# A change to a kernel

A Trainium2 kernel in Tile. Each change is traced through the code before it is run; then its result is given, and at the end why.

## The kernel

This version passes the check below.

~~~python
import math
from contextlib import ExitStack
import concourse.bass as bass
import concourse.tile as tile
from concourse import mybir
from concourse.masks import make_identity
from concourse._compat import with_exitstack
F16 = mybir.dt.float16
F32 = mybir.dt.float32
AF = mybir.ActivationFunctionType
ALU = mybir.AluOpType
AX = mybir.AxisListType
PSUM = bass.MemoryType.PSUM
DRAM = bass.MemoryType.DRAM
P = 128
XS = 1.0
WS = 256.0
KS = 64.0
QS = 16.0
PS = 4096.0
VS = 64.0
START = """
    load1 wkv x0 load0 x1 lw1 w1 load2 make0 a1 make2 proj0 load3 a1 a0 make1 norm0 a0 make3 turn0 lwq2
    proj1 load4 norm1 a1 a1 turn1 proj2 load5 a1 make4 a1 norm2 lwq0 a0 a0 proj3 make5 load7 norm3 a0
    turn2 wq0 turn3 proj4 a1 make7 a0 norm4 turn4 proj5 norm5 wq2 a1 a0 turn5 proj7 a0 norm7 turn7 make6
    qproj0 proj6 norm6 qproj1 qnorm0 qnorm1 turn6 qturn0 qturn1
"""
@with_exitstack
def tile_decoder(ctx: ExitStack, tc: tile.TileContext, x, cx, Wq1, bq1, Wk1, bk1, Wv1, bv1,
                 Wq, Wk, Wv, Wo, qnw, knw, rw, rb, eb, out):
    nc = tc.nc
    B, S, E = x.shape
    L = cx.shape[1]
    D1, H1 = Wq1.shape[1:]
    G1 = Wk1.shape[2]
    J1 = H1 // G1
    NC = E // P
    KVH = Wk.shape[1] // P
    G = Wq.shape[1] // Wk.shape[1]
    NQ = S // P
    NF = L // P
    REM = L - NF * P
    NT = NF + NQ + 1
    NPAIR = (NT + 1) // 2
    TL = NF // 2
    NEX = rw.shape[0]
    assert NF % 2 == 0 and NQ == 2 and 0 < REM < P and NC == 4 and G == 4 and NT == 15
    M1 = D1 * G1
    const = ctx.enter_context(tc.tile_pool(name="const", bufs=1))
    p1 = ctx.enter_context(tc.tile_pool(name="p1", bufs=1))
    p2 = ctx.enter_context(tc.tile_pool(name="p2", bufs=2))
    pst = ctx.enter_context(tc.tile_pool(name="pst", bufs=3))
    pkv = ctx.enter_context(tc.tile_pool(name="pkv", bufs=3))
    pS = ctx.enter_context(tc.tile_pool(name="pS", bufs=8))
    pP = ctx.enter_context(tc.tile_pool(name="pP", bufs=5))
    dr = ctx.enter_context(tc.tile_pool(name="dr", bufs=1, space=DRAM))
    psu = ctx.enter_context(tc.tile_pool(name="psu", bufs=6, space=PSUM))
    psm = ctx.enter_context(tc.tile_pool(name="psm", bufs=1, space=PSUM))
    psv = ctx.enter_context(tc.tile_pool(name="psv", bufs=1, space=PSUM))
    def tps(name):
        return psu.tile([P, 512], F32, tag="u", name=name)
    def split(dst_h, dst_l, src, scale, eng=None):
        nc.scalar.activation(dst_h, src, AF.Copy, scale=scale)
        if scale == 1.0:
            (eng or nc.vector).tensor_tensor(dst_l, src, dst_h, ALU.subtract)
        else:
            nc.vector.scalar_tensor_tensor(dst_l, src, scale, dst_h, ALU.mult, ALU.subtract)
    ident = const.tile([P, P], F32, name="ident")
    make_identity(nc, ident)
    lnps = const.tile([P, 1], F32, name="lnps")
    nc.gpsimd.memset(lnps, math.log(PS))
    mhalf = const.tile([P, 8], F32, name="mhalf")
    nc.gpsimd.memset(mhalf, -0.5)
    wb = const.tile([P, P], F32, name="wb")
    wb2 = p2.tile([P, P], F32, tag="kn", name="wb2", bufs=2)
    nc.sync.dma_start(out=wb, in_=qnw.rearrange("(o d) -> o d", o=1).broadcast_to([P, P]))
    nc.sync.dma_start(out=wb2, in_=knw.rearrange("(o d) -> o d", o=1).broadcast_to([P, P]))
    nc.vector.scalar_tensor_tensor(wb, wb, KS / math.sqrt(P), wb2, ALU.mult, ALU.mult)
    y = [[const.tile([P, E], F32, name=f"y_{b}_{i}") for i in range(NQ)] for b in range(B)]
    done = set()
    U = KVH * B
    def eng(k):
        return nc.gpsimd if k else nc.vector
    W1 = p1.tile([P, 2, NC, 3 * M1], F16, tag="w1", name="W1")
    b1 = p1.tile([P, 3 * M1], F32, tag="b1", name="b1")
    st = {}
    def prep1_load():
        for c in range(0, NC, 2):
            st[c] = pS.tile([P, 2, D1 * H1], F32, tag="S", name=f"w1q_{c}")
            nc.sync.dma_start(out=st[c], in_=Wq1[c * P:(c + 2) * P].rearrange("(c p) d h -> p c (d h)", p=P))
        st[-1] = pS.tile([P, 2, NC, M1], F32, tag="S", name="w1kv")
        nc.sync.dma_start(out=st[-1][:, 0], in_=Wk1.rearrange("(c p) d h -> p c (d h)", p=P))
        nc.sync.dma_start(out=st[-1][:, 1], in_=Wv1.rearrange("(c p) d h -> p c (d h)", p=P))
        st[-2] = bqt = p2.tile([P, D1 * H1], F32, tag="qn", name="bqt", bufs=1)
        nc.sync.dma_start(out=bqt, in_=bq1.rearrange("(o d) h -> o (d h)", o=1).broadcast_to([P, D1 * H1]))
        nc.sync.dma_start(out=b1[:, M1:2 * M1], in_=bk1.rearrange("(o d) h -> o (d h)", o=1).broadcast_to([P, M1]))
        nc.sync.dma_start(out=b1[:, 2 * M1:], in_=bv1.rearrange("(o d) h -> o (d h)", o=1).broadcast_to([P, M1]))
    def prep1():
        bqt = st[-2]
        done.add("w1")
        for c in range(0, NC, 2):
            wf = p2.tile([P, 2, M1], F32, tag="w1f", name=f"w1f_{c}", bufs=1)
            nc.vector.tensor_reduce(wf, st[c].rearrange("p c (m j) -> p c m j", j=J1), AX.X, ALU.add)
            split(W1[:, 0, c:c + 2, 0:M1], W1[:, 1, c:c + 2, 0:M1], wf, WS)
        for j in range(2):
            o = (1 + j) * M1
            split(W1[:, 0, :, o:o + M1], W1[:, 1, :, o:o + M1], st[-1][:, j], WS)
        nc.vector.tensor_reduce(b1[:, 0:M1], bqt.rearrange("p (m j) -> p m j", j=J1), AX.X, ALU.add)
    def layernorm(dst, src, name, eng=None):
        st = p2.tile([P, 6], F32, tag="bnst", name=f"bnst_{name}")
        nc.vector.bn_stats(st, src)
        mv = p2.tile([P, 2], F32, tag="bnmv", name=f"bnmv_{name}")
        nc.vector.bn_aggr(mv, st)
        nc.vector.tensor_scalar(mv[:, 1:2], mv[:, 1:2], 1e-5, None, ALU.add)
        rs = p2.tile([P, 1], F32, tag="bnrs", name=f"bnrs_{name}")
        nc.gpsimd.tensor_tensor(rs, mv[:, 1:2], mhalf[:, 0:1], ALU.pow)
        (eng or nc.vector).tensor_scalar(dst, src, mv[:, 0:1], rs, ALU.subtract, ALU.mult)
    def stage1(b, i):
        n = f"{b}_{i}"
        xt = p2.tile([P, E], F32, tag="xt", name=f"xt_{n}")
        nc.sync.dma_start(out=xt, in_=x[b, i * P:(i + 1) * P, :])
        yield
        tp = tps(f"x1tp_{n}")
        for c in range(NC):
            nc.tensor.transpose(tp[:, c * P:(c + 1) * P], xt[:, c * P:(c + 1) * P], ident)
        xT = p1.tile([P, 2, NC * P], F16, tag="xT", name=f"xT_{n}")
        split(xT[:, 0, :], xT[:, 1, :], tp, XS)
        yield
        assert "w1" in done
        ps = psu.tile([P, 512], F32, tag="u", name=f"p1_{n}")
        mm3(ps[:, :3 * M1], [(xT[:, 0, c * P:(c + 1) * P], xT[:, 1, c * P:(c + 1) * P],
                              W1[:, 0, c, :], W1[:, 1, c, :]) for c in range(NC)])
        if b == 0:
            big = pP.tile([P, 1024], F32, tag="P", name=f"big_{n}")
            qkv = big[:, 0:3 * M1].rearrange("p (a m) -> p a m", a=3)
        else:
            qkv = p1.tile([P, 3, M1], F32, tag="qkv", name=f"qkv_{n}")
        nc.vector.scalar_tensor_tensor(qkv.rearrange("p a m -> p (a m)"), ps[:, :3 * M1], 1.0 / (XS * WS), b1,
                                       ALU.mult, ALU.add)
        yield
        qv = qkv[:, 0, :].rearrange("p (d g) -> p d g", g=G1)
        kv = qkv[:, 1, :].rearrange("p (d g) -> p d g", g=G1)
        vv = qkv[:, 2, :].rearrange("p (e g) -> p g e", g=G1)
        DH = D1 // 2
        if b == 0:
            sc = big[:, 384:640].rearrange("p (d e) -> p d e", d=D1)
            ot = big[:, 640:768].rearrange("p (d g) -> p d g", d=D1)
            mx = big[:, 768:816].rearrange("p (a d) -> p a d", a=3)
        else:
            sc = p1.tile([P, D1, D1], F32, tag="sc", name=f"sc_{n}")
            mx = p1.tile([P, 3, D1], F32, tag="mx1", name=f"mx_{n}")
            ot = p1.tile([P, D1, G1], F32, tag="ot", name=f"ot_{n}")
        for k in range(2):
            dd = slice(k * DH, (k + 1) * DH)
            pr = pS.tile([P, DH, D1, G1], F32, tag="S", name=f"pr_{n}_{k}")
            sh = [P, DH, D1, G1]
            eng(b > 0 or k > 0).tensor_tensor(pr, qv[:, dd].unsqueeze(2).broadcast_to(sh), kv.unsqueeze(1).broadcast_to(sh), ALU.mult)
            nc.vector.tensor_reduce(sc[:, dd], pr, AX.X, ALU.add)
            yield
        nc.vector.tensor_reduce(mx[:, 0, :], sc, AX.X, ALU.max)
        nc.vector.tensor_tensor(sc, sc, mx[:, 0, :].unsqueeze(2).broadcast_to([P, D1, D1]), ALU.subtract)
        nc.scalar.activation(sc, sc, AF.Exp, scale=1.0 / math.sqrt(D1))
        nc.vector.tensor_reduce(mx[:, 1, :], sc, AX.X, ALU.add)
        nc.vector.reciprocal(mx[:, 2, :], mx[:, 1, :])
        yield
        for k in range(2):
            dd = slice(k * DH, (k + 1) * DH)
            pr = pS.tile([P, DH, G1, D1], F32, tag="S", name=f"pr2_{n}_{k}")
            sh = [P, DH, G1, D1]
            eng(b > 0 or k > 0).tensor_tensor(pr, sc[:, dd].unsqueeze(2).broadcast_to(sh), vv.unsqueeze(1).broadcast_to(sh), ALU.mult)
            nc.vector.tensor_reduce(ot[:, dd], pr, AX.X, ALU.add)
            yield
        nc.vector.tensor_tensor(ot, ot, mx[:, 2, :].unsqueeze(2).broadcast_to([P, D1, G1]), ALU.mult)
        nc.vector.tensor_tensor(xt.rearrange("p (m j) -> p m j", j=J1), xt.rearrange("p (m j) -> p m j", j=J1),
                                ot.rearrange("p d g -> p (d g)").unsqueeze(2).broadcast_to([P, M1, J1]), ALU.add)
        layernorm(y[b][i], xt, f"1_{n}")
        done.add(("x1", b, i))
        yield
    def mm3(dst, quads, start=True, stop=True, skip=False):
        n = len(quads)
        for k, (ah, al, bh, bl) in enumerate(quads):
            nc.tensor.matmul(dst, ah, bh, start=start and k == 0, stop=False, skip_group_check=skip)
            nc.tensor.matmul(dst, ah, bl, start=False, stop=False, skip_group_check=skip)
            nc.tensor.matmul(dst, al, bh, start=False, stop=stop and k == n - 1, skip_group_check=skip)
    Wt = {}
    def wprep_kv(h):
        s = pst.tile([P, NC, 2 * P], F32, tag="st", name=f"st_kv_{h}")
        nc.sync.dma_start(out=s[:, :, 0:P], in_=Wk[:, h * P:(h + 1) * P].rearrange("(c p) d -> p c d", p=P))
        nc.sync.dma_start(out=s[:, :, P:], in_=Wv[:, h * P:(h + 1) * P].rearrange("(c p) d -> p c d", p=P))
        w = Wt["kv", h] = p2.tile([P, 2, NC, 2 * P], F16, tag="wkv", name=f"wkv_{h}")
        split(w[:, 0], w[:, 1], s, WS)
    def wload_q(h, a):
        s = Wt["sq", h, a] = pst.tile([P, 2, G * P], F32, tag="st", name=f"st_q_{h}_{a}")
        nc.sync.dma_start(out=s, in_=Wq[a * P:(a + 2) * P, h * G * P:(h + 1) * G * P].rearrange("(c p) d -> p c d", p=P))
    def wprep_q(h, a):
        if ("sq", h, a) not in Wt:
            wload_q(h, a)
        if a == 0:
            Wt["q", h] = p1.tile([P, 2, NC, G * P], F16, tag="wq", name=f"wq_{h}")
        w, s = Wt["q", h], Wt["sq", h, a]
        split(w[:, 0, a:a + 2], w[:, 1, a:a + 2], s, WS)
    def wprep_o(h):
        w = p1.tile([P, 2, G, E], F16, tag="wo", name=f"wo_{h}")
        Wt["o", h] = w
        for a in range(0, G, 2):
            s = pst.tile([P, 2, E], F32, tag="st", name=f"st_o_{h}_{a}")
            r0 = (h * G + a) * P
            nc.sync.dma_start(out=s, in_=Wo[r0:r0 + 2 * P, :].rearrange("(c p) d -> p c d", p=P))
            split(w[:, 0, a:a + 2], w[:, 1, a:a + 2], s, WS)
    kvd = [[dr.tile([P, 2 * 2 * NC * P], F16, name=f"kvd_{b}_{p}") for p in range(NPAIR)] for b in range(B)]
    kvt = {}
    RW = 2 * NC * P
    def nk(t):
        return REM if t == NT - 1 else P
    def kview(tile_, t):
        o = (t % 2) * 2 * NC * P
        return tile_[:, o:o + 2 * NC * P].rearrange("p (l c k) -> p l c k", l=2, c=NC)[:, :, :, :nk(t)]
    def tiles_of(p):
        return [t for t in (2 * p, 2 * p + 1) if t < NT]
    src = {}
    def kv_load(u, p):
        h, b = divmod(u, B)
        if h > 0:
            kt = kvt[u, p] = pkv.tile([P, 2 * 2 * NC * P], F16, tag="kv", name=f"kv_{u}_{p}")
        w = RW if p == NPAIR - 1 else 2 * 2 * NC * P
        if h > 0:
            nc.sync.dma_start(out=kt[:, :w], in_=kvd[b][p][:, :w])
            return
        if p == TL:
            return
        s = (pS if u == 0 else pst).tile([P, 2, E], F32, tag="S" if u == 0 else "st", name=f"cst_{b}_{p}")
        src[b, p] = s
        if p == NPAIR - 1:
            nc.sync.dma_start(out=s[:REM, 0, :], in_=cx[b, NF * P:, :])
        else:
            nc.sync.dma_start(out=s, in_=cx[b, 2 * p * P:(2 * p + 2) * P, :].rearrange("(t p) e -> p t e", p=P))
    def kv_make(u, p):
        h, b = divmod(u, B)
        if h > 0:
            return
        kt = kvt[u, p] = pkv.tile([P, 2 * 2 * NC * P], F16, tag="kv", name=f"kv_{u}_{p}")
        assert p != TL or {("x1", b, 0), ("x1", b, 1)} <= done
        if u == 0 and p in (0, TL):
            for t in tiles_of(p):
                k = nk(t)
                tp = tps(f"kvtp_{b}_{t}")
                for c in range(NC):
                    sc = y[b][t - NF][:, c * P:(c + 1) * P] if p == TL else src[b, p][:k, t % 2, c * P:(c + 1) * P]
                    nc.tensor.transpose(tp[:, c * k:(c + 1) * k], sc, ident[:k, :k])
                v = kview(kt, t)
                split(v[:, 0], v[:, 1], tp[:, :NC * k].rearrange("p (c k) -> p c k", c=NC), XS)
        else:
            nat = (pP if u == 0 else p1).tile([P, 2, 2, E], F16, tag="P" if u == 0 else "nat", name=f"nat_{b}_{p}")
            n, k = len(tiles_of(p)), nk(2 * p)
            if k < P:
                nc.gpsimd.memset(nat[64:, 0], 0.0)
            for e, j in enumerate(range(n) if p == TL else (slice(0, n),)):
                sc = y[b][j] if p == TL else src[b, p][:k, j]
                split(nat[:k, j, 0], nat[:k, j, 1], sc, XS, eng(p == TL or u == 0))
            nc.sync.dma_start(out=kt[:, :n * 2 * NC * P].rearrange("p (a k) -> p a k", k=P),
                              in_=nat[:, :n].rearrange("p j l e -> p (j l e)"), transpose=True)
        w = RW if p == NPAIR - 1 else 2 * 2 * NC * P
        if KVH > 1:
            nc.sync.dma_start(out=kvd[b][p][:, :w], in_=kt[:, :w])
    KT, VT, QT = {}, {}, {}
    kns, qns = {}, {}
    PW = XS * WS
    kring = [const.tile([P, NT, 2, P], F16, name=f"KT_{i}") for i in range(2)]
    VR = 19
    vring = [(const.tile([P, 2, P + 2], F16, name=f"Vh_{i}"), const.tile([P, 2, P], F16, name=f"Vl_{i}")) for i in range(VR)]
    for i in range(VR):
        nc.gpsimd.memset(vring[i][0][:, :, P:P + 1], 1.0)
    vcount, vuse = [0], []
    def proj_new(u):
        KT[u] = kring[u % 2]
        QT[u] = p2.tile([P, NQ, 2, G, P], F16, tag="QT", name=f"QT_{u}")
    def kv_proj(u, p):
        h, b = divmod(u, B)
        wkv = Wt["kv", h]
        ts_ = tiles_of(p)
        n = len(ts_)
        k = nk(ts_[0])
        ps = psu.tile([P, 2, 2 * P], F32, tag="u", name=f"kvp_{u}_{p}")
        for j, t in enumerate(ts_):
            v = kview(kvt[u, p], t)
            mm3(ps[:k, j, :], [(v[:, 0, c], v[:, 1, c], wkv[:, 0, c], wkv[:, 1, c]) for c in range(NC)])
        ss = p2.tile([P, 2], F32, tag="kss", name=f"kss_{u}_{p}")
        kn = p2.tile([P, 2, P], F32, tag="kn", name=f"kn_{u}_{p}", bufs=2)
        for j in range(n):
            nc.scalar.activation(kn[:k, j, :], ps[:k, j, 0:P], AF.Square, accum_out=ss[:k, j:j + 1])
        rk = p2.tile([P, 2], F32, tag="krk", name=f"krk_{u}_{p}")
        nc.gpsimd.tensor_scalar(ss[:k, :n], ss[:k, :n], 1.0 / (P * QS * QS), 1e-6 * PW * PW / (QS * QS), ALU.mult, ALU.add)
        nc.gpsimd.tensor_tensor(rk[:k, :n], ss[:k, :n], mhalf[:k, :n], ALU.pow)
        if vcount[0] >= VR:
            assert ("pv", *vuse[vcount[0] - VR]) in done
        vuse.append((u, p))
        vh, vl = VT[u, p] = vring[vcount[0] % VR]
        vcount[0] += 1
        nc.scalar.activation(vh[:k, :n, 0:P], ps[:k, :n, P:], AF.Copy, scale=VS / PW)
        nc.vector.scalar_tensor_tensor(vl[:k, :n, :], ps[:k, :n, P:], VS / PW, vh[:k, :n, 0:P],
                                       ALU.mult, ALU.subtract)
        kns[u, p] = (kn, rk, ps)
    def kv_n(u, p):
        kn, rk, ps = kns.pop((u, p))
        ts_ = tiles_of(p)
        n, k = len(ts_), nk(ts_[0])
        kh = kns[u, p] = p2.tile([P, 2, 2, P], F16, tag="kh", name=f"kh_{u}_{p}", bufs=2)
        if k < P:
            nc.gpsimd.memset(kh[64:, 0], 0.0)
        for j in range(n):
            nc.scalar.activation(kh[:k, j, 0, :], ps[:k, j, 0:P], AF.Copy, scale=rk[:k, j:j + 1])
        for j in range(n):
            nc.vector.scalar_tensor_tensor(kh[:k, j, 1, :], ps[:k, j, 0:P], rk[:k, j:j + 1], kh[:k, j, 0, :],
                                           ALU.mult, ALU.subtract)
    def kv_tr(u, p):
        assert u < 2 or ("qk", 4 * u - 5, NPAIR - 1) in done
        done.add(("k", u, p))
        kh = kns.pop((u, p))
        ts_ = tiles_of(p)
        n, t0 = len(ts_), ts_[0]
        nc.sync.dma_start(out=KT[u][:, t0:t0 + n].rearrange("p j l k -> p (j l) k"),
                          in_=kh[:, :n].rearrange("p j l d -> p (j l d)"), transpose=True)
    def q_proj(u, i):
        h, b = divmod(u, B)
        wq = Wt["q", h]
        ps = psu.tile([P, G, P], F32, tag="u", name=f"qp_{u}_{i}")
        v = kview(kvt[u, TL], NF + i)
        mm3(ps.rearrange("p g d -> p (g d)"), [(v[:, 0, c], v[:, 1, c], wq[:, 0, c], wq[:, 1, c]) for c in range(NC)])
        ss = p2.tile([P, G], F32, tag="qss", name=f"qss_{u}_{i}")
        qn = p2.tile([P, G, P], F32, tag="qn", name=f"qn_{u}_{i}", bufs=1)
        for g in range(G):
            nc.scalar.activation(qn[:, g, :], ps[:, g, :], AF.Square, accum_out=ss[:, g:g + 1])
        rq = p2.tile([P, G], F32, tag="qrq", name=f"qrq_{u}_{i}")
        nc.gpsimd.tensor_scalar(ss, ss, 1.0 / P, 1e-6 * PW * PW, ALU.mult, ALU.add)
        nc.gpsimd.tensor_tensor(rq, ss, mhalf[:, :G], ALU.pow)
        qns[u, i] = (qn, rq, ps)
    def q_n(u, i):
        qn, rq, ps = qns[u, i]
        for g in range(G):
            nc.vector.scalar_tensor_tensor(qn[:, g, :], ps[:, g, :], rq[:, g:g + 1], wb, ALU.mult, ALU.mult)
    def q_tr(u, i):
        done.add(("q", u, i))
        qn = qns.pop((u, i))[0]
        qh = p2.tile([P, 2, G, P], F16, tag="qh", name=f"qh_{u}_{i}", bufs=1)
        nc.scalar.copy(qh[:, 0], qn)
        eng(u > 0).tensor_tensor(qh[:, 1], qn, qh[:, 0], ALU.subtract)
        nc.sync.dma_start(out=QT[u][:, i].rearrange("p l g k -> p (l g) k"), in_=qh.rearrange("p l g d -> p (l g d)"), transpose=True)
    CH = 4
    NCH = (NT + CH - 1) // CH
    Sc, Pc, Mx, Mb, Acc, Ont, OT = {}, {}, {}, {}, {}, {}, {}
    ES = 1.0 / (KS * QS)
    def qk(n, p):
        u, g = divmod(n, G)
        assert {("k", u, p), ("q", u, 0), ("q", u, 1)} <= done
        done.add(("qk", n, p))
        ts_ = tiles_of(p)
        m = len(ts_)
        ps = psu.tile([P, 2, S], F32, tag="u", name=f"s_{n}_{p}")
        kt, qt = KT[u], QT[u]
        for j, t in enumerate(ts_):
            mm3(ps[:, j, :].rearrange("p (i k) -> p i k", i=NQ), [(kt[:, t, 0], kt[:, t, 1], qt[:, :, 0, g], qt[:, :, 1, g])])
        c, o = divmod(2 * p, CH)
        if o == 0:
            Sc[n, c] = pS.tile([P, CH, S], F32, tag="S", name=f"S_{n}_{c}")
        sv = Sc[n, c][:, o:o + m, :]
        nc.scalar.copy(sv, ps[:, :m, :])
        if p == 0:
            Mx[n] = p2.tile([P, 2, S], F32, tag="M", name=f"M_{n}")
        elif p == 1:
            nc.vector.tensor_tensor(Mx[n], ps, Sc[n, 0][:, 0:2, :], ALU.max)
        elif m == 2:
            nc.vector.tensor_tensor(Mx[n], ps, Mx[n], ALU.max)
        else:
            k = nk(NT - 1)
            nc.vector.tensor_tensor(Mx[n][:k, 0, :], ps[:k, 0, :], Mx[n][:k, 0, :], ALU.max)
    def qmax(n):
        M = Mx.pop(n)
        m = p2.tile([P, S], F32, tag="M1", name=f"M1_{n}")
        nc.vector.tensor_reduce(m, M.rearrange("p t q -> p q t"), AX.X, ALU.max)
        Mb[n] = m
    def qmax_t(n):
        m = Mb[n]
        mt = psm.tile([P, 2, NQ, P], F32, tag="m", name=f"mt_{n}")
        for i in range(NQ):
            nc.tensor.transpose(mt[:, 0, i, :], m[:, i * P:(i + 1) * P], ident)
        mq = p2.tile([P, NQ], F32, tag="mq", name=f"mq_{n}")
        nc.vector.tensor_reduce(mq, mt[:, 0], AX.X, ALU.max)
        Mb[n] = mt, mq
    def qmax_b(n):
        mt, mq = Mb[n]
        for i in range(NQ):
            nc.tensor.transpose(mt[:, 1, i, :], mq[:, i:i + 1].broadcast_to([P, P]), ident)
        Mb[n] = mt[:, 1].rearrange("p i q -> p (i q)")
    def soft(n, c):
        s = Sc.pop((n, c))
        m = min(CH, NT - c * CH)
        sv = s[:, :m, :]
        nc.vector.tensor_tensor(sv, sv, Mb[n].unsqueeze(1).broadcast_to([P, m, S]), ALU.subtract)
        pt = pP.tile([P, 2, CH, S], F16, tag="P", name=f"P_{n}_{c}")
        Pc[n, c] = pt
        nc.scalar.activation(pt[:, 0, :m, :], sv, AF.Exp, bias=lnps, scale=ES)
        nc.scalar.activation(sv, sv, AF.Exp, bias=lnps, scale=ES)
        nc.gpsimd.tensor_tensor(pt[:, 1, :m, :], sv, pt[:, 0, :m, :], ALU.subtract)
    def pv(n, t):
        u, g = divmod(n, G)
        vh, vl = VT[u, t // 2]
        if g == G - 1 and t == tiles_of(t // 2)[-1]:
            done.add(("pv", u, t // 2))
        v1, v0 = vh[:, t % 2, 0:P + 1], vl[:, t % 2, :]
        c, o = divmod(t, CH)
        pt = Pc[n, c]
        if t == 0:
            Acc[n] = psv.tile([P, 2, 2 * P], F32, tag="v", name=f"o_{n}")
        k = nk(t)
        for i in range(NQ):
            a = Acc[n][:, i, :]
            ph = pt[:k, 0, o, i * P:(i + 1) * P]
            pl = pt[:k, 1, o, i * P:(i + 1) * P]
            nc.tensor.matmul(a[:, :P + 1], ph, v1[:k], start=t == 0 and i == 0, stop=False, skip_group_check=True)
            nc.tensor.matmul(a[:, :P], ph, v0[:k], start=False, stop=False, skip_group_check=True)
            nc.tensor.matmul(a[:, :P + 1], pl, v1[:k], start=False, stop=t == NT - 1 and i == NQ - 1,
                             skip_group_check=True)
    def oevac(n):
        u, g = divmod(n, G)
        a = Acc.pop(n)
        rl = p2.tile([P, NQ], F32, tag="rl", name=f"rl_{n}")
        nc.vector.reciprocal(rl, a[:, :, P])
        if u == U - 1:
            o = Ont[n] = p2.tile([P, NQ, P], F32, tag="kn", name=f"on_{n}", bufs=2)
            nc.vector.tensor_tensor(o, a[:, :, :P], rl.unsqueeze(2).broadcast_to([P, NQ, P]), ALU.mult)
            return
        oh = Ont[n] = p2.tile([P, 2, NQ, P], F16, tag="oh", name=f"oh_{n}", bufs=2)
        for i in range(NQ):
            nc.scalar.activation(oh[:, 0, i], a[:, i, :P], AF.Copy, scale=rl[:, i:i + 1])
        for i in range(NQ):
            nc.vector.scalar_tensor_tensor(oh[:, 1, i], a[:, i, :P], rl[:, i:i + 1], oh[:, 0, i], ALU.mult, ALU.subtract)
    def o_tr(n):
        u, g = divmod(n, G)
        o = Ont.pop(n)
        d = OT[n] = p2.tile([P, 2, S], F16, tag="OT", name=f"OT_{n}", bufs=6)
        if u == U - 1:
            tp = tps(f"otp_{n}")
            for i in range(NQ):
                nc.tensor.transpose(tp[:, i * P:(i + 1) * P], o[:, i, :], ident)
            nc.scalar.copy(d[:, 0, :], tp[:, :S])
            nc.vector.tensor_tensor(d[:, 1, :], tp[:, :S], d[:, 0, :], ALU.subtract)
            return
        nc.sync.dma_start(out=d.rearrange("p l (i k) -> p (l i) k", i=NQ), in_=o.rearrange("p l i d -> p (l i d)"), transpose=True)
    wps = {}
    def wout(u, i, g0, g1):
        h, b = divmod(u, B)
        wo = Wt["o", h]
        d = [OT[4 * u + g] for g in range(g0, g1)]
        if g0 == 0:
            wps[u, i] = tps(f"wo_{u}_{i}")
        ps = wps[u, i]
        mm3(ps, [(d[g - g0][:, 0, i * P:(i + 1) * P], d[g - g0][:, 1, i * P:(i + 1) * P], wo[:, 0, g], wo[:, 1, g])
                 for g in range(g0, g1)], start=g0 == 0, stop=g1 == G)
        if g1 < G:
            return
        nc.vector.scalar_tensor_tensor(y[b][i], ps, 1.0 / (VS * WS), y[b][i], ALU.mult, ALU.add)
        if h == KVH - 1:
            done.add(("y", b, i))
    X3 = {}
    def prep3():
        X3["rw"] = rwT = p1.tile([P, NC, NEX], F32, tag="b1", name="rwT")
        X3["rb"] = rbb = p1.tile([P, NEX], F32, tag="rbb", name="rbb")
        X3["eb"] = ebt = p1.tile([NEX, E], F32, tag="w1", name="ebt")
        nc.sync.dma_start(out=rbb, in_=rb.rearrange("(o e) -> o e", o=1).broadcast_to([P, NEX]))
        nc.sync.dma_start(out=ebt, in_=eb)
        r = p2.tile([NEX, E], F32, tag="xt", name="rw_in")
        nc.sync.dma_start(out=r, in_=rw)
        tp = tps("rwtp")
        for c in range(NC):
            nc.tensor.transpose(tp[:, c * NEX:(c + 1) * NEX], r[:, c * P:(c + 1) * P], ident[:NEX, :NEX])
        nc.vector.tensor_copy(rwT.rearrange("p c e -> p (c e)"), tp[:, :NC * NEX])
    def stage3(b, i):
        n = f"{b}_{i}"
        assert ("y", b, i) in done
        x2 = p2.tile([P, E], F32, tag="xt", name=f"x2_{n}")
        layernorm(x2, y[b][i], f"2_{n}")
        tp = tps(f"x2tp_{n}")
        for c in range(NC):
            nc.tensor.transpose(tp[:, c * P:(c + 1) * P], x2[:, c * P:(c + 1) * P], ident)
        xT = p1.tile([P, NC, P], F32, tag="xT", name=f"x2T_{n}")
        nc.scalar.copy(xT.rearrange("p c k -> p (c k)"), tp)
        yield
        lp = tps(f"lg_{n}")
        for c in range(NC):
            nc.tensor.matmul(lp[:, :NEX], xT[:, c, :], X3["rw"][:, c, :], start=c == 0, stop=c == NC - 1)
        w = p1.tile([P, 2, NEX], F32, tag="ew", name=f"ew_{n}", bufs=2)
        v = p1.tile([P, 16], F32, tag="ev", name=f"ev_{n}", bufs=2)
        nc.vector.tensor_tensor(w[:, 0], lp[:, :NEX], X3["rb"], ALU.add)
        nc.vector.tensor_reduce(v[:, 8:9], w[:, 0], AX.X, ALU.max, negate=True)
        nc.scalar.activation(w[:, 0], w[:, 0], AF.Exp, bias=v[:, 8:9], accum_out=v[:, 9:10])
        nc.vector.reciprocal(v[:, 10:11], v[:, 9:10])
        nc.vector.tensor_scalar(w[:, 0], w[:, 0], v[:, 10:11], None, ALU.mult)
        nc.vector.max(v[:, 0:8], w[:, 0])
        nc.vector.match_replace(w[:, 1], v[:, 0:8], w[:, 0], 0.0)
        nc.vector.tensor_tensor(w[:, 1], w[:, 0], w[:, 1], ALU.subtract)
        nc.vector.tensor_reduce(v[:, 11:12], v[:, 0:8], AX.X, ALU.add)
        nc.vector.tensor_scalar(v[:, 12:13], v[:, 11:12], 1.0, None, ALU.add)
        yield
        wp = tps(f"wt_{n}")
        nc.tensor.transpose(wp[:NEX, :P], w[:, 1], ident)
        wT = p1.tile([NEX, P], F32, tag="ewT", name=f"ewT_{n}", bufs=2)
        nc.vector.tensor_copy(wT, wp[:NEX, :P])
        bp = tps(f"bm_{n}")
        nc.tensor.matmul(bp, wT, X3["eb"], start=True, stop=True)
        nc.vector.scalar_tensor_tensor(x2, x2, v[:, 12:13], bp, ALU.mult, ALU.add)
        layernorm(x2, x2, f"3_{n}")
        nc.sync.dma_start(out=out[b, i * P:(i + 1) * P, :], in_=x2)
        yield
    x0 = [stage1(0, i) for i in range(NQ)]
    first = dict(x0=lambda: next(x0[0]), x1=lambda: next(x0[1]), lw1=prep1_load, w1=prep1,
                 wkv=lambda: wprep_kv(0))
    for i in range(NQ):
        first[f"a{i}"] = lambda i=i: next(x0[i], None)
        first[f"lwq{2 * i}"] = lambda i=i: wload_q(0, 2 * i)
        first[f"wq{2 * i}"] = lambda i=i: wprep_q(0, 2 * i)
        for k, f in (("qproj", q_proj), ("qnorm", q_n), ("qturn", q_tr)):
            first[f"{k}{i}"] = lambda f=f, i=i: f(0, i)
    for p in range(NPAIR):
        for k, f in (("load", kv_load), ("make", kv_make), ("proj", kv_proj), ("norm", kv_n), ("turn", kv_tr)):
            first[f"{k}{p}"] = lambda f=f, p=p: f(0, p)
    proj_new(0)
    for k in START.split():
        first[k]()
    work = []
    def at(pos, f, *a):
        work.append((pos, len(work), lambda: f(*a)))
    def spread(lo, hi, gen, parts):
        for k in range(parts):
            at(lo + (hi - lo) * k / parts, next, gen, None)
    MAXT, MAXB, EXP, EXPS = 0.07, 0.16, 0.26, 0.2
    PV, OUT = 2.05, 3.37
    WOUT = OUT + 4.03
    at(2.7, wprep_o, 0)
    at(4 * (U - B) + 3, prep3)
    for b in range(1, B):
        for i in range(NQ):
            lo = 4 * (b - 1) - 3 + 1.6 * i
            spread(lo, lo + 1.6, stage1(b, i), 9)
    for h in range(1, KVH):
        at(4 * B * h - 7, wprep_kv, h)
        at(4 * B * h - 6, wprep_q, h, 0)
        at(4 * B * h - 6, wprep_q, h, 2)
        at(4 * B * h + OUT + 0.58, wprep_o, h)
    for u in range(U):
        h, b = divmod(u, B)
        if u > 0:
            t0 = 4 * (u - 1)
            at(t0 - 0.01, proj_new, u)
            steps = [("kv", p) for p in range(NPAIR) if p != TL]
            z = 5 if h == 0 else 1
            steps[z:z] = [("kv", TL), ("q", 0), ("q", 1)]
            step = 3.8 / len(steps)
            for k, (what, v) in enumerate(steps):
                pos = t0 + step * k
                norm, turn = min(pos + 0.8 * step, 4 * u - 0.006), min(pos + 1.6 * step, 4 * u - 0.005)
                if what == "kv":
                    at(pos - 3 * step, kv_load, u, v)
                    at(pos - 0.8 * step if h == 0 else pos, kv_make, u, v)
                    at(pos, kv_proj, u, v)
                    at(norm, kv_n, u, v)
                    at(turn, kv_tr, u, v)
                else:
                    at(pos, q_proj, u, v)
                    at(norm, q_n, u, v)
                    at(turn, q_tr, u, v)
        for g in range(G):
            n = 4 * u + g
            for p in range(NPAIR):
                at(n + p / NPAIR + 0.001, qk, n, p)
            at(n + 1.0, qmax, n)
            at(n + 1.0 + MAXT, qmax_t, n)
            at(n + 1.0 + MAXB, qmax_b, n)
            for c in range(NCH):
                at(n + 1.0 + EXP + EXPS * c, soft, n, c)
            for t in range(NT):
                at(n + PV + t / NT, pv, n, t)
            at(n + PV + 1.02, oevac, n)
            at(n + OUT, o_tr, n)
        for i in range(NQ):
            if u == U - 1:
                at(4 * u + OUT + 2.03 + 0.02 + 0.1 * i, wout, u, i, 0, G - 1)
                at(4 * u + OUT + 3.03 + 0.01 * i, wout, u, i, G - 1, G)
            else:
                at(4 * u + WOUT + 0.5 * i, wout, u, i, 0, G)
            if h == KVH - 1:
                lo = 4 * u + WOUT + 0.55 + 0.1 * i - 1.5 * (u == U - 1)
                spread(lo, lo + 1, stage3(b, i), 4)
    for _, _, f in sorted(work, key=lambda w: w[:2]):
        f()
_INS = ['x', 'ctx_4096', 'L0_attn_Wq', 'L0_attn_bq', 'L0_attn_Wk', 'L0_attn_bk', 'L0_attn_Wv', 'L0_attn_bv',
        'L0_xattn_Wq', 'L0_xattn_Wk', 'L0_xattn_Wv', 'L0_xattn_Wo', 'L0_xattn_q_norm_w', 'L0_xattn_k_norm_w',
        'L0_ffn_router_weight', 'L0_ffn_router_bias', 'L0_ffn_expert_bias']
def kernel(**inputs):
    import numpy as _np
    import concourse.bacc as _bacc
    import concourse.tile as _tile
    from concourse import mybir as _mybir
    from concourse.bass_utils import run_bass_kernel_spmd as _run
    nc = _bacc.Bacc("TRN2", target_bir_lowering=False, num_devices=1)
    arrays, args = {}, []
    for name in _INS:
        a = _np.ascontiguousarray(inputs[name])
        arrays[f"in_{name}_dram"] = a
        args.append(nc.dram_tensor(f"in_{name}_dram", a.shape, _mybir.dt.from_np(a.dtype), kind="ExternalInput").ap())
    outs = [(inputs["x"].shape, "float32")]
    for i, (shape, dtype) in enumerate(outs):
        dt = _mybir.dt.from_np(_np.dtype(dtype))
        args.append(nc.dram_tensor(f"out_{i}_dram", shape, dt, kind="ExternalOutput").ap())
    with _tile.TileContext(nc, schedule_with_timeline_sim=True) as tc:
        tile_decoder(tc, *args)
    r = _run(nc, [arrays], core_ids=[0])
    return r.results[0]["out_0_dram"]
~~~

## The check

Each version is built for the chip and then run in the instruction-level simulator with its race detector on. The run must end, and the outputs must be finite and agree with the reference within bounds. A version can fail by a data race, a semaphore race, a deadlock, NaN or inf, wrong values, a read of memory that it has not written, or a refusal by the build. The simulator fills memory that was never written with NaN and refuses most reads of bytes that still belong to an earlier tile. Tile gives a tile its slot at its first write; tiles of one tag take their slots in the order in which the code first writes them, while other ready work may be reordered; a deadlock over slots is found when the kernel is built.

## Change 1, to the kernel above

~~~diff
--- before.py
+++ after.py
@@ -23,7 +23,7 @@
     load1 wkv x0 load0 x1 lw1 w1 load2 make0 a1 make2 proj0 load3 a1 a0 make1 norm0 a0 make3 turn0 lwq2
     proj1 load4 norm1 a1 a1 turn1 proj2 load5 a1 make4 a1 norm2 lwq0 a0 a0 proj3 make5 load7 norm3 a0
     turn2 wq0 turn3 proj4 a1 make7 a0 norm4 turn4 proj5 norm5 wq2 a1 a0 turn5 proj7 a0 norm7 turn7 make6
-    qproj0 proj6 norm6 qproj1 qnorm0 qnorm1 turn6 qturn0 qturn1
+    qproj0 proj6 norm6 qnorm0 turn6 qturn0 qproj1 qnorm1 qturn1
 """
 @with_exitstack
 def tile_decoder(ctx: ExitStack, tc: tile.TileContext, x, cx, Wq1, bq1, Wk1, bk1, Wv1, bv1,
@@ -590,8 +590,9 @@
             if h == KVH - 1:
                 lo = 4 * u + WOUT + 0.55 + 0.1 * i - 1.5 * (u == U - 1)
                 spread(lo, lo + 1, stage3(b, i), 4)
-    for _, _, f in sorted(work, key=lambda w: w[:2]):
-        f()
+    with tc.manual_schedule():
+        for _, _, f in sorted(work, key=lambda w: w[:2]):
+            f()
 _INS = ['x', 'ctx_4096', 'L0_attn_Wq', 'L0_attn_bq', 'L0_attn_Wk', 'L0_attn_bk', 'L0_attn_Wv', 'L0_attn_bv',
         'L0_xattn_Wq', 'L0_xattn_Wk', 'L0_xattn_Wv', 'L0_xattn_Wo', 'L0_xattn_q_norm_w', 'L0_xattn_k_norm_w',
         'L0_ffn_router_weight', 'L0_ffn_router_bias', 'L0_ffn_expert_bias']
~~~

### Trace

1. Hunk by hunk.
 - START: the tail `qproj0 proj6 norm6 qproj1 qnorm0 qnorm1 turn6 qturn0 qturn1` becomes `qproj0 proj6 norm6 qnorm0 turn6 qturn0 qproj1 qnorm1 qturn1`. It touches tags `qn` (bufs=1), `qh` (bufs=1), `qss`, `qrq`, PSUM tag `u`, and `QT`.
 - Tail loop: the sorted `work` list runs inside `with tc.manual_schedule():`. No tile, shape or index changes; only the freedom to reorder does. Every tag written from `work` is affected. START stays outside.

2. START. Does each step still find its inputs? `qnorm0` needs `qns[0, 0]` from `qproj0`; `qturn0` pops it; `qproj1` creates `qns[0, 1]`; then `qnorm1` and `qturn1`. `turn6` follows `norm6` and finds its `kh`. No key is missing, and the assert in `qk` on `("q", 0, 0)` and `("q", 0, 1)` is met before `work` begins.

3. START, slots. Formerly `qn_0_1` was first written, by the Square in `qproj1`, before `qn_0_0` had been read by `qturn0`. With one buffer that first write waits for the later reads. The new text puts `nc.scalar.copy(qh[:, 0], qn)` of i=0 and the subtraction ahead of the next Square, so this tail now works in written order. For `qh`, i=1's copy waits for i=0's transpose DMA, already issued. This hunk closes.

4. Meaning of the second hunk. The body of `manual_schedule` is not printed. Its name and the START edit indicate that instructions keep the written order on each engine. The next question is whether `work`, in sorted order, ever makes an engine wait on something later in its own stream.

5. `work`, tag `qn`, u=1 (taking B at least 2, so h=0). `steps` has seven kv entries plus three inserted at z=5, so step = 3.8/10 = 0.38 and t0 = 0. Index 5 is `("kv", TL)`, index 6 `("q", 0)`, index 7 `("q", 1)`.
 - q_proj(1,0) at 2.28, q_n(1,0) at 2.584, q_tr(1,0) at 2.28 + 0.608 = 2.888.
 - q_proj(1,1) at 2.66, q_n(1,1) at 2.964, q_tr(1,1) at 3.268.
 The clamps 4u-0.006 = 3.994 and 3.995 do not bite. Hence q_proj(1,1) comes before q_tr(1,0).

6. Engines for that pair. q_proj(1,1) runs `nc.scalar.activation(qn[:, g, :], ..., AF.Square, ...)` on ScalarE, first write of `qn_1_1` in the single slot. It must wait until `qn_1_0` is released. The last users of `qn_1_0` are `nc.scalar.copy(qh[:, 0], qn)`, also ScalarE, at 2.888, and the GpSimd subtraction, which itself reads `qh[:, 0]`. In written order ScalarE sits at the Square, and the copy that would free the slot is behind it. The Trainium skill gives ScalarE a strict FIFO queue, so nothing passes. This is a cycle within one engine. It is the pattern that START was edited to remove, left in place here.

7. Does a later head repeat it? For h>0, z=1, so q entries stand at indices 2 and 3 with the same 0.38 step; turn at +0.608 again exceeds the next projection at +0.38. Every u>0 has the fault.

8. Tag `wq`, bufs=1. If KVH > 1 and B=2, `wprep_q(1, 0)` is at 4*2-6 = 2.0, whereas q_proj(1,0) and q_proj(1,1), which read `wq_0`, are at 2.28 and 2.66. The ScalarE split into `wq_1` would wait for PE reads that come later. Those PE reads need `kv_make(1, TL)` at 0.38*5-0.304 = 1.596, already issued, so PE itself might reach them; but PE also needs `u` banks freed by ScalarE work behind the split, such as q_proj(1,0)'s Squares and the `nc.scalar.copy(sv, ...)` in qk. B and KVH are not printed; this is a second possible jam, not needed for the finding.

9. Tag `v`, psv bufs=1: pv(n+1, 0) at n+3.05 precedes oevac(n) at n+3.07. PE waits on VectorE and ScalarE reads written slightly later. Per-engine order lets those engines go on, unless they need PE work placed between; a single global order would jam. Here the outcome depends on the unprinted body.

10. Others. `m`: mt_n from n+1.07, last soft at n+1.86, next mt at n+2.07, so in order. `M`: two buffers, popped at n+1.0. `wo`: wprep_o(h) at 4Bh+3.95 follows the last wout at 4Bh+3.9. `kn` in kv_proj is only a Square target and frees at once. No data hazard appears, since Tile still makes the semaphores.

11. Weighing. The START hunk is sound. Under kept order the `qn` cycle of step 6 occurs on every schedule with U > 1 and precedes any output. The forecast is a deadlock over slots found at the build. Remaining doubt: `manual_schedule` may be looser than its name, in which case the old reordering would rescue it.

Verdict before the run: it deadlocks (chance of passing: 14 in 100).

### Result

The version deadlocked.

~~~text
DeadlockException: Deadlock detected!
Tile st_o_0_2_1627 (needed by I-1628, InstDMACopy from kernel.py::208) is waiting for a slot of tag 'st' of pool 'pst' (bufs=3); all of that tag's slots are held by cst_1_5_1403, cst_1_7_1485, st_o_0_0_1623.
Tile qn_1_1_1614 (needed by I-1615, InstActivation from kernel.py::332) is waiting for a slot of tag 'qn' of pool 'p2' (bufs=1); all of that tag's slots are held by qn_1_0_1501.
If the tiles on a line above must be live at the same time, raise bufs= for their tag or give some of them another tag.
  line 615, in kernel: with _tile.TileContext(nc, schedule_with_timeline_sim=True) as tc:
~~~

## Trying a fix

Step 6 found it: `qn_1_1_1614`, wanted by activation I-1615, waits on `qn_1_0_1501`. Tag `st` follows: the split freeing `st_o_0_0_1623` queues behind that Square. A repair must order each release before reuse; steps 8 and 9, `prep3` and `xT` show the same slip.

~~~diff
--- before.py
+++ after.py
@@ -537,5 +537,5 @@
     WOUT = OUT + 4.03
     at(2.7, wprep_o, 0)
-    at(4 * (U - B) + 3, prep3)
+    at(4 * (U - B) + 7.2, prep3)
     for b in range(1, B):
         for i in range(NQ):
@@ -544,6 +544,6 @@
     for h in range(1, KVH):
         at(4 * B * h - 7, wprep_kv, h)
-        at(4 * B * h - 6, wprep_q, h, 0)
-        at(4 * B * h - 6, wprep_q, h, 2)
+        at(4 * B * h - 5, wprep_q, h, 0)
+        at(4 * B * h - 5, wprep_q, h, 2)
         at(4 * B * h + OUT + 0.58, wprep_o, h)
     for u in range(U):
@@ -568,5 +568,5 @@
                     at(pos, q_proj, u, v)
                     at(norm, q_n, u, v)
-                    at(turn, q_tr, u, v)
+                    at(norm, q_tr, u, v)
         for g in range(G):
             n = 4 * u + g
@@ -580,5 +580,5 @@
             for t in range(NT):
                 at(n + PV + t / NT, pv, n, t)
-            at(n + PV + 1.02, oevac, n)
+            at(n + PV + 0.98, oevac, n)
             at(n + OUT, o_tr, n)
         for i in range(NQ):
@@ -589,5 +589,5 @@
                 at(4 * u + WOUT + 0.5 * i, wout, u, i, 0, G)
             if h == KVH - 1:
-                lo = 4 * u + WOUT + 0.55 + 0.1 * i - 1.5 * (u == U - 1)
+                lo = 4 * u + WOUT + 0.55 + 0.3 * i - 1.5 * (u == U - 1)
                 spread(lo, lo + 1, stage3(b, i), 4)
     with tc.manual_schedule():
~~~

`q_tr` now stands at +0.304, ahead of the next Square at +0.38. `oevac` at n+3.03 precedes `pv` of the next head at n+3.05; `wprep_q` follows the last reader of `wq_0`; `prep3` at +7.2 still precedes `stage3` at +7.95; the second `xT` write follows the first tile's matmuls. No buffer is added. The P tag reaches exactly 5 and `kv` exactly 3, so an unseen count or the unprinted B and KVH are the remaining doubt. Chance of passing: 77 in 100.

The patched version passed the check.

The build and check now pass, so the `qn` cycle is cured in the checker; the patched version was not run on a chip. `manual_schedule` and the START edit stay. What is given up is the gap between `q_n` and `q_tr`. "A repair must order each release before reuse" is too strong: `bufs=2` for `qn` would also break the cycle, if space allows. The other four moves are unproven, `xT` among them. That `prep3` shows the same slip is not borne out where KVH > 1 or B = 2: `stage1`, which holds the earlier uses of its tags `b1`, `w1` and `xt`, is then written in full before the old position of `prep3`.

## Why change 1 failed

The rule that decides the case is that a first write waits for a slot and, under kept order, nothing on its engine passes it. The first half is in the check's text; the strict FIFO of ScalarE is in the Trainium skill's page on the tensor engine. That queue is strict in both versions; what the change took away is Tile's freedom to choose the order. Before the change the tail was free to be reordered, so the copy could be issued ahead of the next Square, and one `qn` buffer was enough.

On a chip. The build stops while the instructions are being ordered, so no program exists and nothing reaches a chip.

The trace in hindsight. The forecast was right, by the true cause; steps 5 and 6 decided it and hold.

Step 4 rested on the unprinted `manual_schedule`; the result supports its guess that order is kept. Step 10 omitted `st`, the tag of the message's other line, and `xT`, whose second first write in `stage3` stood at +8.05, before the first tile's matmuls at +8.20.

The jams of steps 8 (`wq`) and 9 (`v`) are not named in the message. The patched version moves both places together with the cure, so no run shows whether either would have stopped the build.

To carry over. When a change fixes the written order of work that was freely reordered, count the live tiles of each tag against its `bufs`. Where all slots are held, the first write of the next tile must not stand ahead of work that the release of a slot needs, either on its own engine or through waits on other engines. A last read written later on another engine is safe if nothing it needs stands behind that first write.
